# A change to a kernel

A Trainium2 kernel in raw Bass. Each change is traced through the code before it is run; then its result is given, and at the end why.

## The reference

~~~python
import numpy as np
import jax
import jax.numpy as jnp
def _softmax(x, axis=-1):
    return jax.nn.softmax(x, axis=axis)
def _gelu(x):
    return jax.nn.gelu(x, approximate=True)
def _silu(x):
    return jax.nn.silu(x)
def _sigmoid(x):
    return jax.nn.sigmoid(x)
def _layernorm(x, axis=-1, eps=1e-05):
    m = jnp.mean(x, axis=axis, keepdims=True)
    v = jnp.var(x, axis=axis, keepdims=True)
    return (x - m) / jnp.sqrt(v + eps)
def _scatter_add(tgt, idx, src, axis=0):
    return tgt.at[idx].add(src)
def _segment_sum(src, seg, n):
    return jax.ops.segment_sum(src, seg, n)
kernel_name = 'mk_adaln_ffn_d1_seqx_r8_d6c93b'
def setup_inputs(seed: int=0):
    np.random.seed(seed)
    _w = jnp.asarray
    def _rec_inputs():
        import jax
        import jax.numpy as jnp
        _rk = jax.random.key(seed)
        x = -7.109e-05 + 0.9999 * jax.random.normal(jax.random.fold_in(_rk, 1), (8, 128, 128), jnp.float32)
        _lenS = 128 - jax.random.randint(jax.random.fold_in(_rk, 7), (8,), 0, max(1, 128 // 4) + 1, jnp.int32)
        _lenS2 = 128 - jax.random.randint(jax.random.fold_in(_rk, 8), (8,), 0, max(1, 128 // 4) + 1, jnp.int32)
        itok_B_0_8 = jax.random.randint(jax.random.fold_in(_rk, 11), (8,), 0, 9, jnp.int32)
        return (x, itok_B_0_8)
    x, itok_B_0_8 = _rec_inputs()
    def _L0_cond_setup():
        import jax, jax.numpy as jnp
        import numpy as np
        LN_EPS = 1e-05
        key = jax.random.key(seed)
        ks = jax.random.split(key, 8)
        B, S, H, A, L = (32, 256, 128, 32, 10)
        return {'hidden_states': jax.random.normal(ks[0], (B, S, H), dtype=jnp.float32), 'language_ids': jax.random.randint(ks[1], (B,), 0, L, dtype=jnp.int64), 'W1': jax.random.normal(ks[2], (L, H, A), dtype=jnp.float32) * (1.0 / np.sqrt(H)), 'b1': jnp.zeros((L, A), dtype=jnp.float32), 'W2': jax.random.normal(ks[3], (L, A, H), dtype=jnp.float32) * (1.0 / np.sqrt(A)), 'b2': jnp.zeros((L, H), dtype=jnp.float32), 'gamma': jnp.ones((L, H), dtype=jnp.float32), 'beta': jnp.zeros((L, H), dtype=jnp.float32)}
    _L0_cond_all = _L0_cond_setup()
    _L0_cond_in = {k: v for k, v in _L0_cond_all.items() if k in ('W1', 'b1', 'W2', 'b2', 'gamma', 'beta')}
    del _L0_cond_all
    def _L0_ffn_setup():
        import jax, jax.numpy as jnp
        import numpy as np
        S, B, D, FF, E = (128, 2, 128, 256, 8)
        key = jax.random.key(seed)
        ks = jax.random.split(key, 8)
        s = 0.02
        return {'hidden_states': jax.random.normal(ks[0], (S, B, D), dtype=jnp.float32), 'router_w': jax.random.normal(ks[1], (E, D), dtype=jnp.float32) * s, 'expert_gate': jax.random.normal(ks[2], (E, D, FF), dtype=jnp.float32) * s, 'expert_up': jax.random.normal(ks[3], (E, D, FF), dtype=jnp.float32) * s, 'expert_down': jax.random.normal(ks[4], (E, FF, D), dtype=jnp.float32) * s, 'shared_gate': jax.random.normal(ks[5], (D, FF), dtype=jnp.float32) * s, 'shared_up': jax.random.normal(ks[6], (D, FF), dtype=jnp.float32) * s, 'shared_down': jax.random.normal(ks[7], (FF, D), dtype=jnp.float32) * s}
    _L0_ffn_all = _L0_ffn_setup()
    _L0_ffn_in = {k: v for k, v in _L0_ffn_all.items() if k in ('router_w', 'expert_gate', 'expert_up', 'expert_down', 'shared_gate', 'shared_up', 'shared_down')}
    del _L0_ffn_all
    return {'x': x, 'itok_B_0_8': itok_B_0_8, 'L0_cond_W1': _L0_cond_in['W1'], 'L0_cond_b1': _L0_cond_in['b1'], 'L0_cond_W2': _L0_cond_in['W2'], 'L0_cond_b2': _L0_cond_in['b2'], 'L0_cond_gamma': _L0_cond_in['gamma'], 'L0_cond_beta': _L0_cond_in['beta'], 'L0_ffn_router_w': _L0_ffn_in['router_w'], 'L0_ffn_expert_gate': _L0_ffn_in['expert_gate'], 'L0_ffn_expert_up': _L0_ffn_in['expert_up'], 'L0_ffn_expert_down': _L0_ffn_in['expert_down'], 'L0_ffn_shared_gate': _L0_ffn_in['shared_gate'], 'L0_ffn_shared_up': _L0_ffn_in['shared_up'], 'L0_ffn_shared_down': _L0_ffn_in['shared_down']}
def reference(x, itok_B_0_8, L0_cond_W1, L0_cond_b1, L0_cond_W2, L0_cond_b2, L0_cond_gamma, L0_cond_beta, L0_ffn_router_w, L0_ffn_expert_gate, L0_ffn_expert_up, L0_ffn_expert_down, L0_ffn_shared_gate, L0_ffn_shared_up, L0_ffn_shared_down):
    import jax
    import jax.numpy as jnp
    def _L0_cond_ref(hidden_states, language_ids, W1, b1, W2, b2, gamma, beta):
        import jax, jax.numpy as jnp
        import numpy as np
        LN_EPS = 1e-05
        w1 = W1[language_ids]
        w2 = W2[language_ids]
        h = jnp.einsum('bsh,bha->bsa', hidden_states, w1) + b1[language_ids][:, None, :]
        h = jax.nn.relu(h)
        adapted = jnp.einsum('bsa,bah->bsh', h, w2) + b2[language_ids][:, None, :]
        x = hidden_states + adapted
        mean = jnp.mean(x, axis=-1, keepdims=True)
        var = jnp.mean(jnp.square(x - mean), axis=-1, keepdims=True)
        normed = (x - mean) * jax.lax.rsqrt(var + LN_EPS)
        return normed * gamma[language_ids][:, None, :] + beta[language_ids][:, None, :]
    def _L0_ffn_ref(hidden_states, router_w, expert_gate, expert_up, expert_down, shared_gate, shared_up, shared_down):
        import jax, jax.numpy as jnp
        import numpy as np
        S, B, D, FF, E = (128, 2, 128, 256, 8)
        seq, bs, d = hidden_states.shape
        n_experts = expert_gate.shape[0]
        x = hidden_states.reshape(-1, d)
        logits = jnp.einsum('td,ed->te', x, router_w)
        top_logit = jnp.max(logits, axis=-1)
        top_idx = jnp.argmax(logits, axis=-1)
        score = jax.nn.sigmoid(top_logit)
        onehot = jax.nn.one_hot(top_idx, n_experts, dtype=x.dtype)
        xs = x * score[:, None]
        g = jnp.einsum('td,edf->etf', xs, expert_gate)
        u = jnp.einsum('td,edf->etf', xs, expert_up)
        h = jax.nn.silu(g) * u
        eo = jnp.einsum('etf,efd->etd', h, expert_down)
        moe_out = jnp.einsum('te,etd->td', onehot, eo)
        sh = jax.nn.silu(x @ shared_gate) * (x @ shared_up) @ shared_down
        return (moe_out + sh).reshape(seq, bs, d)
    x = x + _L0_ffn_ref(_L0_cond_ref(x, itok_B_0_8, L0_cond_W1, L0_cond_b1, L0_cond_W2, L0_cond_b2, L0_cond_gamma, L0_cond_beta), L0_ffn_router_w, L0_ffn_expert_gate, L0_ffn_expert_up, L0_ffn_expert_down, L0_ffn_shared_gate, L0_ffn_shared_up, L0_ffn_shared_down)
    return x
_drawn_inputs = setup_inputs
def setup_inputs(seed=0):
    import zlib
    import numpy as np
    out = dict(_drawn_inputs(seed))
    spreads = {'L0_cond_b1': (0.0, 0.8),
     'L0_cond_b2': (0.0, 0.8),
     'L0_cond_gamma': (1.0, 0.6),
     'L0_cond_beta': (0.0, 0.8)}
    factors = {'L0_cond_W1': 8.0,
     'L0_cond_W2': 8.0,
     'L0_ffn_router_w': 8.0,
     'L0_ffn_expert_gate': 8.0,
     'L0_ffn_expert_up': 8.0,
     'L0_ffn_expert_down': 8.0,
     'L0_ffn_shared_gate': 6.311,
     'L0_ffn_shared_up': 6.285,
     'L0_ffn_shared_down': 6.283}
    for name, (base, spread) in spreads.items():
        noise = np.random.default_rng([zlib.crc32(name.encode()), seed]).standard_normal(out[name].shape)
        drawn = base * np.exp(spread * noise) if base else spread * noise
        out[name] = jnp.asarray(drawn.astype(out[name].dtype))
    for name, factor in factors.items():
        out[name] = (out[name] * factor).astype(out[name].dtype)
    return out
~~~

## The kernel

This version passes the check below. Parts that the changes do not touch are left out, as marked.

~~~python
from contextlib import ExitStack
import concourse.bass as bass
from concourse import mybir
from concourse.alu_op_type import AluOpType as ALU
P = 128
F32 = mybir.dt.float32
BF16 = mybir.dt.bfloat16
I32 = mybir.dt.int32
U32 = mybir.dt.uint32
ACT = mybir.ActivationFunctionType
AX_X = mybir.AxisListType.X
LN_EPS = 1e-5
def adaln_moe_kernel(nc, x, ids, w1rw, w2b2, lang_vecs, shared_w, expert_w, out):
    S, B, H = x.shape
    A1, L, _ = w2b2.shape
    A = A1 - 1
    E = expert_w.shape[1]
    K2 = 2
    FF = K2 * P
    T = B * S
    assert S == P and H == P and shared_w.shape[1] == 2 * FF + K2 * H
    GROUPS = 2
    GB = B // GROUPS
    OVER = (T - P) // P
    TILES = E + OVER
    RARE = 4
    FIRST, KEPT, USED = 0, E, 2 * E
    AGAIN = 2 * E + 1
    ALL = AGAIN + E
    COUNT = ALL + 1
    ROW = H + 1
    NO_TOKEN = 4 * T
    slots_x = nc.dram_tensor("slots_x", (TILES * P, ROW), F32, kind="Internal").ap()
    slots_r = nc.dram_tensor("slots_r", (TILES * P, H), F32, kind="Internal").ap()
    out_rows = out.rearrange("b s h -> (b s) h")
    with ExitStack() as ctx:
        def sb(name, shape, dt=F32):
            return ctx.enter_context(nc.sbuf_tensor(name, shape, dt))
        def sem(name):
            return ctx.enter_context(nc.semaphore(name))
        bank = [ctx.enter_context(nc.psum_tensor(f"bank{i}", [P, 512], F32)) for i in range(8)]
        ident = sb("ident", [P, P])
        tri = sb("tri", [P, P], BF16)
        ones = sb("ones", [P, P], BF16)
        rev = sb("rev", [P, E])
        home = sb("home", [P, E])
# ... lines 47 to 54 left out
        lang_no = sb("lang_no", [P, 1])
        empty_row = sb("empty_row", [P, ROW])
        x_tok = sb("x_tok", [P, B, H])
        ids_sb = sb("ids_sb", [L, B], I32)
# ... lines 59 to 94 left out
        table = sb("table", [P, AGAIN])
        slot = sb("slot", [P, B], U32)
        starts = sb("starts", [1, E])
        starts_kept = sb("starts_kept", [1, E])
        past = sb("past", [1, OVER, 2, E - 1])
        past_sum = sb("past_sum", [1, OVER])
        own = sb("own", [1, OVER])
        over_ex_f = sb("over_ex_f", [1, OVER])
        over_size = sb("over_size", [1, 1], I32)
        over_ex = sb("over_ex", [1, OVER], I32)
        x_rows = sb("x_rows", [P, B, ROW])
        sg = sb("sg", [P, 2, 512])
        hs = sb("hs", [P, K2, T])
        r_rows = sb("r_rows", [P, B, H])
        slot_x = sb("slot_x", [P, TILES, ROW])
        slot_r = sb("slot_r", [P, TILES, H])
        exT = sb("exT", [P, 2, P])
        eg = sb("eg", [P, 2, FF])
        eh = sb("eh", [P, 3, FF])
        ehT = sb("ehT", [P, 2, K2, P])
        y = sb("y", [P, TILES, H])
        x_in = [sem(f"x_in{i}") for i in range(GROUPS)]
        ids_in, vec_in, w1_in, w2_in = sem("ids_in"), sem("vec_in"), sem("w1_in"), sem("w2_in")
        sh_in, ex_in = sem("sh_in"), sem("ex_in")
        pool_const, dve_const, warm_set = sem("pool_const"), sem("dve_const"), sem("warm_set")
        lang_hot_done, params_ps, params_done = sem("lang_hot_done"), sem("params_ps"), sem("params_done")
        w1_even, w1_odd = sem("w1_even"), sem("w1_odd")
        xT_ps, xT_act, xT_dve = sem("xT_ps"), sem("xT_act"), sem("xT_dve")
        hT_ps, hT_act, hT_dve, v_ps = sem("hT_ps"), sem("hT_act"), sem("hT_dve"), sem("v_ps")
        stats_done, mv_done, std_done = sem("stats_done"), sem("mv_done"), sem("std_done")
        rstd_done, z_bias_done = sem("rstd_done"), sem("z_bias_done")
        z_act, z_dve, zT_ps, nT_act, nT_dve = sem("z_act"), sem("z_dve"), sem("zT_ps"), sem("nT_act"), sem("nT_dve")
        logits_ps, top_done, tanh_done, score_done = sem("logits_ps"), sem("top_done"), sem("tanh_done"), sem("score_done")
        is_top_done, ranked_done, first_done, hot_done = sem("is_top_done"), sem("ranked_done"), sem("first_done"), sem("hot_done")
        score_pool = sem("score_pool")
        count_ps, over_n_done, pos_ps, shift_ps = sem("count_ps"), sem("over_n_done"), sem("pos_ps"), sem("shift_ps")
        home_hot_done, place_hot_done, at_home_done = sem("home_hot_done"), sem("place_hot_done"), sem("at_home_done")
        table_done, near_done, at_near_done = sem("table_done"), sem("near_done"), sem("at_near_done")
        beyond_done, far_done, at_last_done, slot_done = sem("beyond_done"), sem("far_done"), sem("at_last_done"), sem("slot_done")
        starts_step, over_ex_done = sem("starts_step"), sem("over_ex_done")
        n_ps, scaled = sem("n_ps"), sem("scaled")
        fill_x, fill_r, x_out, r_out = sem("fill_x"), sem("fill_r"), sem("x_out"), sem("r_out")
        sg_ps, su_ps, sg_done, hs_done = sem("sg_ps"), sem("su_ps"), sem("sg_done"), sem("hs_done")
        sd_ps, r_done = sem("sd_ps"), sem("r_done")
        PIECES = [(E, E + 1), (E + 1, E + RARE), (0, 3), (3, E), (E + RARE, TILES)]
        slot_x_in = [sem(f"slot_x_in{i}") for i in range(len(PIECES))]
        slot_r_in = [sem(f"slot_r_in{i}") for i in range(len(PIECES))]
        class Run:
            def __init__(self, name, tiles, lag, copied):
                self.lag = lag
                self.copied = copied
                self.tiles = tiles
                self.n = len(tiles)
                self.over = sum(t >= E for t in tiles)
                self.exT_ps, self.exT_done = sem(f"{name}_exT_ps"), sem(f"{name}_exT_done")
                self.gu_ps, self.eg_done, self.eh_done = sem(f"{name}_gu_ps"), sem(f"{name}_eg_done"), sem(f"{name}_eh_done")
                self.ehT_ps, self.ehT_done = sem(f"{name}_ehT_ps"), sem(f"{name}_ehT_done")
                self.y_ps, self.y_copied = sem(f"{name}_y_ps"), sem(f"{name}_y_copied")
                self.y_done, self.y_out = sem(f"{name}_y_done"), sem(f"{name}_y_out")
        rare = Run("rare", list(range(E + RARE, TILES)), lag=2, copied=1)
        main = Run("main", list(range(E, E + RARE)) + list(range(E)), lag=7, copied=8)
        def rare_in_use(engine):
            engine.wait_ge(over_ex_done, 2)
            return engine.value_load(over_size[0:1, 0:1], min_val=0, max_val=P * OVER) > P * RARE
        def piece_of(j):
            return next(i for i, (a, b) in enumerate(PIECES) if a <= j < b)
        WARM, VEC = 4, 5
        N_ROWS, NUM, TABLE = 6, 2, 3
        X_T = (0, 1, 0, 0)
        SH_BANKS = [(0, 1), (7, 5)]
        SH_Y = (4, 6, 2, 7)
        EX_X, EX_GU, EX_H, EX_Y = (2, 5), (0, 1), (4, 7), (3, 6)
        def pair(g, odd):
            return slice(g * GB + odd, (g + 1) * GB, 2)
        PAIRS = (0, 2, 1, 3, 4, 6, 5, 7)
        def pair_no(b):
            return 2 * (b // GB) + b % 2 + 1
        def h_place(b):
            at = (b % GB) // 2
            return bank[6 + b % 2][0:A, at * S:(at + 1) * S]
        def v_place(b):
            at = (b % GB) // 2
            return bank[(2, 3, 4, 5)[2 * (b // GB) + b % 2]][:, at * H:(at + 1) * H]
        def z_place(b):
            return bank[(0, 1, 6, 7, 7, 5, 4, 2)[b]][:, 0:S]
        numbers_ps = bank[NUM][:, 0:GB * E]
        def sh_y_place(b):
            return bank[SH_Y[b % len(SH_Y)]][:, 0:H]
        HT_ACT = (0, 2, 4, 6, 5, 7)
        HT_DVE = (1, 3)
        NT_DVE = (0, 4, 6)
        NT_ACT = (1, 2, 3, 5, 7)
        def relu_done(b):
            return (hT_dve, HT_DVE.index(b) + 1) if b in HT_DVE else (hT_act, HT_ACT.index(b) + 1)
        Z_ORDER = (0, 1, 2, 3, 4, 6, 5, 7)
        def zT_ready(b):
            return zT_ps, Z_ORDER.index(b) + 1
        def z_done(b):
            return (z_act if b % 2 else z_dve, b // 2 + 1)
        def nT_done(b):
            return (nT_dve, NT_DVE.index(b) + 1) if b in NT_DVE else (nT_act, NT_ACT.index(b) + 1)
        def load_numbers(engine, row, n, high):
            values = []
            for i in range(0, n, 4):
                regs = [engine.alloc_register(f"{row.name}_{k}") for k in range(i, min(i + 4, n))]
                engine.reg_load(regs, row[0:1, i:i + len(regs)])
                values += [engine.snap(r, min_val=0, max_val=high) for r in regs]
            return values
        block = ctx.enter_context(nc.Block())
        @block.sync
        def _(sp):
            sp.dma_start(x_tok[:, 0:GB, :], x[:, 0:GB, :]).then_inc(x_in[0], 16)
            sp.dma_start(vec_rows[:], lang_vecs).then_inc(vec_in, 16)
            sp.dma_start(w2_all[:], w2b2).then_inc(w2_in, 16)
            sp.dma_start(sh_w[:], shared_w).then_inc(sh_in, 16)
            sp.wait_ge(dve_const, 3)
            sp.dma_start(slots_x.rearrange("(j p) w -> p j w", p=P),
                         empty_row[:].unsqueeze(1).to_broadcast([P, TILES, ROW])).then_inc(fill_x, 16)
            sp.dma_start(ex_w[:, 0:E // 2, :], expert_w[:, 0:E // 2, :]).then_inc(ex_in, 16)
            sp.dma_start(ex_w[:, E // 2:E, :], expert_w[:, E // 2:E, :]).then_inc(ex_in, 16)
            sp.dma_start(slots_r.rearrange("(j p) h -> p j h", p=P),
                         empty_row[:, 0:H].unsqueeze(1).to_broadcast([P, TILES, H])).then_inc(fill_r, 16)
            sp.wait_ge(x_out, 16 * B)
            for i, (a, b) in enumerate(PIECES):
                sp.dma_start(slot_x[:, a:b, :], slots_x[a * P:b * P, :].rearrange("(j p) w -> p j w", p=P)
                             ).then_inc(slot_x_in[i], 16)
            sp.wait_ge(r_out, 16 * B)
            for i, (a, b) in enumerate(PIECES):
                sp.dma_start(slot_r[:, a:b, :], slots_r[a * P:b * P, :].rearrange("(j p) h -> p j h", p=P)
                             ).then_inc(slot_r_in[i], 16)
            sp.wait_ge(slot_x_in[-1], 16)
            sp.wait_ge(slot_r_in[-1], 16)
            with sp.If(rare_in_use(sp)):
                sp.wait_ge(rare.y_out, 16 * rare.n)
            sp.wait_ge(main.y_out, 16 * main.n)
        @block.gpsimd
        def _(pool):
            nc.gpsimd.memset(ident[:], 0.0).then_inc(pool_const, 1)
            pool.wait_ge(pool_const, 1)
            nc.gpsimd.affine_select(out=ident[:], in_=ident[:], compare_op=ALU.not_equal, fill=1.0, base=0,
                                    pattern=[[-1, P]], channel_multiplier=1).then_inc(pool_const, 1)
            nc.gpsimd.iota(lang_no[:], [[0, 1]], base=0, channel_multiplier=1,
                           allow_small_or_imprecise_dtypes=True).then_inc(pool_const, 1)
            pool.wait_ge(ids_in, 16)
            lang = load_numbers(nc.gpsimd, ids_sb, B, L - 1)
            pool.wait_ge(w1_in, 16)
            for b in range(0, B, 2):
                nc.gpsimd.tensor_copy(w1_sel[:, b:b + 1, :], w1_all[:, bass.ds(lang[b], 1), :]).then_inc(w1_even, 1)
            nc.gpsimd.memset(tri[:], 1.0).then_inc(pool_const, 1)
            nc.gpsimd.memset(from_first[:, FIRST:E], float(P)).then_inc(pool_const, 1)
            nc.gpsimd.memset(from_first[:, KEPT:KEPT + E], 0.0).then_inc(pool_const, 1)
            nc.gpsimd.memset(from_first[:, USED:USED + 1], float(P)).then_inc(pool_const, 1)
            nc.gpsimd.memset(from_first[:, AGAIN:ALL], -float(P)).then_inc(pool_const, 1)
            nc.gpsimd.memset(from_all[:], float(P)).then_inc(pool_const, 1)
            pool.wait_ge(pool_const, 9)
            nc.gpsimd.affine_select(out=tri[:], in_=tri[:], compare_op=ALU.is_gt, fill=0.0, base=0,
                                    pattern=[[1, P]], channel_multiplier=-1).then_inc(pool_const, 1)
# ... lines 252 to 256 left out
            nc.gpsimd.affine_select(out=from_first[:, AGAIN:ALL], in_=from_first[:, AGAIN:ALL], compare_op=ALU.is_gt,
                                    fill=float(P), base=0, pattern=[[1, E]], channel_multiplier=-1).then_inc(pool_const, 1)
            pool.wait_ge(pool_const, 13)
            nc.gpsimd.affine_select(out=from_first[:, AGAIN:ALL], in_=from_first[:, AGAIN:ALL],
                                    compare_op=ALU.not_equal, fill=0.0, base=0, pattern=[[1, E]],
# ... lines 262 to 264 left out
            nc.gpsimd.iota(rev[:], [[-1, E]], base=E, channel_multiplier=0,
                           allow_small_or_imprecise_dtypes=True).then_inc(pool_const, 1)
            nc.gpsimd.iota(home[:], [[P, E]], base=0, channel_multiplier=0,
                           allow_small_or_imprecise_dtypes=True).then_inc(pool_const, 1)
            nc.gpsimd.iota(behind[:], [[-P, E]], base=P * (E - 1), channel_multiplier=0,
                           allow_small_or_imprecise_dtypes=True).then_inc(pool_const, 1)
            nc.gpsimd.iota(thresholds[:], [[P, OVER]], base=P, channel_multiplier=0,
                           allow_small_or_imprecise_dtypes=True).then_inc(pool_const, 1)
            nc.gpsimd.iota(bounds[:], [[P, OVER], [-P, E - 1]], base=P * (E - 2), channel_multiplier=0,
                           allow_small_or_imprecise_dtypes=True).then_inc(pool_const, 1)
            nc.gpsimd.iota(steps[:], [[P, OVER]], base=0, channel_multiplier=0,
                           allow_small_or_imprecise_dtypes=True).then_inc(pool_const, 1)
            nc.gpsimd.iota(x_rows[:, :, H].bitcast(I32), [[P, B]], base=0, channel_multiplier=1).then_inc(pool_const, 1)
            pool.wait_ge(tanh_done, 1)
            nc.gpsimd.tensor_scalar(score[:, 0:GB], half_tanh[:, 0:GB], 0.5, 0.5, ALU.mult, ALU.add
                                    ).then_inc(score_pool, 1)
            pool.wait_ge(pool_const, 22)
            pool.wait_ge(fill_x, 16)
            for b in range(B):
                pool.wait_ge(slot_done, b // GB + 1)
                pool.wait_ge(scaled, b + 1)
                nc.gpsimd.indirect_dma_start(
                    out=slots_x, out_offset=bass.IndirectOffsetOnAxis(ap=slot[:, b:b + 1], axis=0),
                    in_=x_rows[:, b, :], in_offset=None).then_inc(x_out, 16)
            pool.wait_ge(fill_r, 16)
            for b in range(B):
                pool.wait_ge(r_done, b + 1)
                nc.gpsimd.indirect_dma_start(
                    out=slots_r, out_offset=bass.IndirectOffsetOnAxis(ap=slot[:, b:b + 1], axis=0),
                    in_=r_rows[:, b, :], in_offset=None).then_inc(r_out, 16)
            def tiles_out(run):
                for i, tile in enumerate(run.tiles):
                    pool.wait_ge(slot_x_in[piece_of(tile)], 16)
                    pool.wait_ge(run.y_done, i + 1)
                    nc.gpsimd.indirect_dma_start(
                        out=out_rows,
                        out_offset=bass.IndirectOffsetOnAxis(ap=slot_x[:, tile, H:H + 1].bitcast(U32), axis=0),
                        in_=y[:, tile, :], in_offset=None, bounds_check=T - 1, oob_is_err=False,
                    ).then_inc(run.y_out, 16)
            with nc.gpsimd.If(rare_in_use(nc.gpsimd)):
                tiles_out(rare)
            tiles_out(main)
        @block.tensor
        def _(pe):
            def keep_warm(bk, n, blocks=4):
                for _ in range(n):
                    nc.tensor.matmul(bank[bk][:, 0:blocks * P], warm[:], warm[:].unsqueeze(1).to_broadcast([P, blocks, P]),
                                     start=True, stop=True)
            def turn_tokens(g):
                pe.wait_ge(x_in[g], 16)
                for b in range(g * GB, (g + 1) * GB):
                    half = 2 * g + (b % GB) // 2
                    at = b % 2 if g == 0 else b % GB
                    last = nc.tensor.transpose(bank[X_T[half]][:, at * S:(at + 1) * S], x_tok[:, b, :], ident[:])
                    if b % 2:
                        last.then_inc(xT_ps, 1)
            def start_v(g):
                for odd in range(2):
                    nc.tensor.matmul(bank[2 + 2 * g + odd][:, 0:2 * H], ident[:], x_tok[:, pair(g, odd), :],
                                     start=True, stop=False, skip_group_check=True)
            def adapter_down(g):
                for b in PAIRS[g * GB:(g + 1) * GB]:
                    if g:
                        pe.wait_ge(xT_act, 2)
                    else:
                        pe.wait_ge(xT_act if b < 2 else xT_dve, 1)
                    pe.wait_ge(w1_odd if b % 2 else w1_even, b // 2 + 1)
                    last = nc.tensor.matmul(h_place(b), w1_sel[:, b, :], xT[:, b, :], start=True, stop=True)
                    if b % GB >= 2:
                        last.then_inc(hT_ps, 1)
            def adapter_up(b):
                pe.wait_ge(*relu_done(b))
                last = nc.tensor.matmul(v_place(b), hT[:, b, :], w2_all[:, bass.ds(lang[b], 1), :], start=False,
                                        stop=(b % GB >= 2), skip_group_check=True)
                if b % GB >= 2:
                    last.then_inc(v_ps, 1)
# ... lines 341 to 382 left out
            def shared_up(i, u, first=0, end=GB):
# ... lines 384 to 389 left out
                if end == GB:
                    last.then_inc(su_ps if u else sg_ps, 1)
            def shared_down(b):
                pe.wait_ge(hs_done, K2 * (b // GB + 1))
# ... lines 394 to 397 left out
                if b >= len(SH_Y):
                    pe.wait_ge(r_done, b - len(SH_Y) + 1)
                for k in range(K2):
                    last = nc.tensor.matmul(sh_y_place(b), hs[:, k, b * S:(b + 1) * S],
# ... lines 402 to 404 left out
            def turn_n(g):
                if g:
                    pe.wait_ge(scaled, GB)
                for b in range(g * GB, (g + 1) * GB):
                    last = nc.tensor.transpose(bank[N_ROWS][:, (b % GB) * H:(b % GB + 1) * H], nT[:, b, :], ident[:])
                last.then_inc(n_ps, 1)
            def count(g):
                pe.wait_ge(hot_done, g + 1)
                for b in range(g * GB, (g + 1) * GB):
                    last = nc.tensor.matmul(bank[TABLE][0:E, COUNT:COUNT + 1], hot[:, b, :], ones[:, 0:1],
                                            start=False, stop=False, skip_group_check=True)
                last.then_inc(count_ps, 1)
# ... lines 417 to 463 left out
            def expert_tiles(run, expert):
                def turn_x(i):
                    pe.wait_ge(slot_x_in[piece_of(run.tiles[i])], 16)
                    if i >= 2:
                        pe.wait_ge(run.exT_done, i - 1)
                    nc.tensor.transpose(bank[EX_X[i % 2]][:, 0:P], slot_x[:, run.tiles[i], 0:H], ident[:]
                                        ).then_inc(run.exT_ps, 1)
                def gate_up(i):
                    pe.wait_ge(run.exT_done, i + 1)
                    if i >= 2:
                        pe.wait_ge(run.eh_done, i - 1)
                    if i < run.over:
                        last = nc.tensor.matmul(bank[EX_GU[i % 2]][:], exT[:, i % 2, :],
                                                ex_w[:, bass.ds(expert[i], 1), 0:2 * FF], start=True, stop=True)
                    else:
                        for k in range(2 * K2):
                            last = nc.tensor.matmul(bank[EX_GU[i % 2]][:, k * P:(k + 1) * P],
                                                    ex_w[:, expert[i], k * P:(k + 1) * P], exT[:, i % 2, :],
                                                    start=True, stop=True)
                    last.then_inc(run.gu_ps, 1)
                def turn_h(i):
                    pe.wait_ge(run.eh_done, i + 1)
                    if i >= 2:
                        pe.wait_ge(run.ehT_done, i - 1)
                    for k in range(K2):
                        last = nc.tensor.transpose(bank[EX_H[i % 2]][:, k * P:(k + 1) * P],
                                                   eh[:, i % 3, k * P:(k + 1) * P], ident[:])
                    last.then_inc(run.ehT_ps, 1)
                def down(i):
                    if i < run.over:
                        pe.wait_ge(run.ehT_done, i + 1)
                    else:
                        pe.wait_ge(run.eh_done, i + 1)
                    if i >= 2:
                        pe.wait_ge(*((run.y_copied, i - 1) if i - 2 < run.copied else (run.y_done, i - 1)))
                    for k in range(K2):
                        hidden = ehT[:, i % 2, k, :] if i < run.over else eh[:, i % 3, k * P:(k + 1) * P]
                        last = nc.tensor.matmul(bank[EX_Y[i % 2]][:, 0:H], hidden,
                                                ex_w[:, bass.ds(expert[i], 1), 2 * FF + k * H:2 * FF + (k + 1) * H],
                                                start=(k == 0), stop=(k == K2 - 1))
                    last.then_inc(run.y_ps, 1)
                turn_x(0)
                for i in range(run.n + 2):
                    if i + 1 < run.n:
                        turn_x(i + 1)
                    if i - 2 >= run.over:
                        down(i - 2)
                    if i < run.n:
                        gate_up(i)
                    if 0 <= i - 2 < run.over:
                        down(i - 2)
                    if 1 <= i <= run.over:
                        turn_h(i - 1)
            pe.wait_ge(r_done, B)
            pe.wait_ge(ex_in, 32)
            with nc.tensor.If(rare_used):
                expert_tiles(rare, expert[RARE:])
                pe.wait_ge(rare.y_done, rare.n)
            expert_tiles(main, expert[:RARE] + list(range(E)))
        @block.scalar
        def _(act):
            act.dma_start(ids_sb[:], ids.rearrange("(a b) -> a b", a=1).to_broadcast([L, B])).then_inc(ids_in, 16)
            act.dma_start(w1_rw[:], w1rw).then_inc(w1_in, 16)
            act.dma_start(x_tok[:, GB:B, :], x[:, GB:B, :]).then_inc(x_in[1], 16)
            act.wait_ge(warm_set, 2)
            nc.scalar.activation(std[:, 0:1], eps[:], ACT.Sqrt)
            def relu(b):
                act.wait_ge(hT_ps, pair_no(b))
                nc.scalar.activation(hT[0:A, b, :], h_place(b), ACT.Relu, bias=params[0:A, b:b + 1]
                                     ).then_inc(hT_act, 1)
            def deviation(g):
                act.wait_ge(mv_done, (g + 1) * GB)
                nc.scalar.activation(std[:, g * GB:(g + 1) * GB], mv[:, g * GB:(g + 1) * GB, 1], ACT.Sqrt, bias=eps[:]
                                     ).then_inc(std_done, 1)
            def normalize(b):
                act.wait_ge(z_bias_done, b // GB + 1)
                nc.scalar.activation(z[:, b, :], v_place(b), ACT.Identity, scale=rstd[:, b:b + 1],
                                     bias=z_bias[:, b:b + 1]).then_inc(z_act, 1)
            def affine(b):
                act.wait_ge(*zT_ready(b))
                nc.scalar.activation(nT[:, b, :], z_place(b), ACT.Identity, scale=params[:, B + b:B + b + 1],
                                     bias=params[:, 2 * B + b:2 * B + b + 1]).then_inc(nT_act, 1)
            def half_tanhs(g):
                act.wait_ge(top_done, g + 1)
                nc.scalar.activation(half_tanh[:, g * GB:(g + 1) * GB], top[:, g * GB:(g + 1) * GB], ACT.Tanh, scale=0.5
                                     ).then_inc(tanh_done, 1)
            def gate_silu(i):
                act.wait_ge(sg_ps, i + 1)
                if i >= 2:
                    act.wait_ge(hs_done, i - 1)
                nc.scalar.activation(sg[:, i % 2, :], bank[SH_BANKS[i % K2][0]][:], ACT.Silu).then_inc(sg_done, 1)
            def scale_rows(b):
                act.wait_ge(n_ps, b // GB + 1)
                act.wait_ge(score_done if b // GB else score_pool, 1)
                nc.scalar.activation(x_rows[:, b, 0:H], bank[N_ROWS][:, (b % GB) * H:(b % GB + 1) * H],
                                     ACT.Copy, scale=score[:, b:b + 1]).then_inc(scaled, 1)
# ... lines 560 to 575 left out
            deviation(1)
            act.wait_ge(std_done, GROUPS)
            nc.scalar.activation(half_tanh[:, B - 1:B], eps[:], ACT.Silu)
            half_tanhs(0)
# ... lines 580 to 592 left out
            def expert_tiles(run):
                def x_evacuate(i):
                    act.wait_ge(run.exT_ps, i + 1)
                    if i >= 2:
                        act.wait_ge(run.gu_ps, i - 1)
                    nc.scalar.activation(exT[:, i % 2, :], bank[EX_X[i % 2]][:, 0:P], ACT.Copy).then_inc(run.exT_done, 1)
                def h_evacuate(i):
                    act.wait_ge(run.ehT_ps, i + 1)
                    if i >= 2:
                        act.wait_ge(run.y_ps, i - 1)
                    nc.scalar.activation(ehT[:, i % 2, :, :], bank[EX_H[i % 2]][:, 0:FF], ACT.Copy).then_inc(run.ehT_done, 1)
                x_evacuate(0)
                for i in range(run.n + 1):
                    if i + 1 < run.n:
                        x_evacuate(i + 1)
                    if i < run.n:
                        act.wait_ge(run.gu_ps, i + 1)
                        if i >= 2:
                            act.wait_ge(run.eh_done, i - 1)
                        nc.scalar.activation(eg[:, i % 2, :], bank[EX_GU[i % 2]][:, 0:FF], ACT.Silu
                                             ).then_inc(run.eg_done, 1)
                    if 1 <= i <= run.over:
                        h_evacuate(i - 1)
            with nc.scalar.If(rare_in_use(nc.scalar)):
                expert_tiles(rare)
                act.wait_ge(rare.eh_done, rare.n)
            expert_tiles(main)
        @block.vector
        def _(dve):
            nc.vector.memset(warm[:], 0.0).then_inc(warm_set, 1)
            nc.vector.memset(eps[:], LN_EPS).then_inc(warm_set, 1)
            nc.vector.memset(hT[A:A + 1, :, :], 1.0).then_inc(dve_const, 1)
            nc.vector.memset(empty_row[:], 0.0).then_inc(dve_const, 1)
            dve.wait_ge(dve_const, 2)
            nc.vector.memset(empty_row[:, H:ROW].bitcast(I32), NO_TOKEN).then_inc(dve_const, 1)
            nc.vector.memset(ones[:], 1.0).then_inc(dve_const, 1)
            dve.wait_ge(ids_in, 16)
            dve.wait_ge(pool_const, 3)
            nc.vector.tensor_scalar(lang_hot[:], ids_sb[:], lang_no[0:L, :], None, ALU.is_equal).then_inc(lang_hot_done, 1)
            lang = load_numbers(nc.vector, ids_sb, B, L - 1)
            dve.wait_ge(w1_in, 16)
            def select_w1(b):
                nc.vector.tensor_copy(w1_sel[:, b:b + 1, :], w1_all[:, bass.ds(lang[b], 1), :]).then_inc(w1_odd, 1)
            def relu(b):
                dve.wait_ge(hT_ps, pair_no(b))
                nc.vector.tensor_scalar(hT[0:A, b, :], h_place(b), params[0:A, b:b + 1], 0.0,
                                        ALU.add, ALU.max).then_inc(hT_dve, 1)
            def statistics(b):
                dve.wait_ge(v_ps, pair_no(b))
                nc.vector.bn_stats(stats[:, b, :], v_place(b)).then_inc(stats_done, 1)
            def mean_var(b):
                dve.wait_ge(stats_done, PAIRS.index(b) + 1)
                nc.vector.bn_aggr(mv[:, b, :], stats[:, b, :]).then_inc(mv_done, 1)
            def deviation(g):
                dve.wait_ge(std_done, g + 1)
                nc.vector.reciprocal(rstd[:, g * GB:(g + 1) * GB], std[:, g * GB:(g + 1) * GB]).then_inc(rstd_done, 1)
            def bias_of_z(g):
                dve.wait_ge(rstd_done, g + 1)
                nc.vector.scalar_tensor_tensor(out=z_bias[:, g * GB:(g + 1) * GB], in0=mv[:, g * GB:(g + 1) * GB, 0],
                                               scalar=-1.0, in1=rstd[:, g * GB:(g + 1) * GB],
                                               op0=ALU.mult, op1=ALU.mult).then_inc(z_bias_done, 1)
            def normalize(b):
                dve.wait_ge(rstd_done, b // GB + 1)
                nc.vector.tensor_scalar(z[:, b, :], v_place(b), mv[:, b, 0:1], rstd[:, b:b + 1],
                                        ALU.subtract, ALU.mult).then_inc(z_dve, 1)
            def affine(b):
                dve.wait_ge(*zT_ready(b))
                dve.wait_ge(params_done, 2)
                nc.vector.tensor_scalar(nT[:, b, :], z_place(b), params[:, B + b:B + b + 1],
                                        params[:, 2 * B + b:2 * B + b + 1], ALU.mult, ALU.add).then_inc(nT_dve, 1)
            select_w1(1)
            select_w1(3)
# ... lines 665 to 687 left out
            def shared_hidden(i):
                g, k = i // K2, i % K2
                dve.wait_ge(sg_done, i + 1)
                dve.wait_ge(su_ps, i + 1)
                nc.vector.tensor_tensor(hs[:, k, g * GB * S:(g + 1) * GB * S], sg[:, i % 2, :], bank[SH_BANKS[k][1]][:],
                                        ALU.mult).then_inc(hs_done, 1)
            def residual(b):
                dve.wait_ge(sd_ps, b + 1)
                nc.vector.tensor_tensor(r_rows[:, b, :], sh_y_place(b), x_tok[:, b, :], ALU.add).then_inc(r_done, 1)
            def of(g, t):
                return t[:, g * GB:(g + 1) * GB]
            def numbers(g):
                return numbers_ps.rearrange("p (b e) -> p b e", b=GB)
            def every_batch(row):
                return row.unsqueeze(1).to_broadcast([P, GB, E])
            def find_top(g):
                dve.wait_ge(logits_ps, g + 1)
                nc.vector.tensor_reduce(of(g, top), numbers(g), AX_X, ALU.max).then_inc(top_done, 1)
            def find_is_top(g):
                dve.wait_ge(top_done, g + 1)
                nc.vector.tensor_tensor(of(g, is_top), numbers(g), of(g, top).unsqueeze(2).to_broadcast([P, GB, E]),
                                        ALU.is_equal).then_inc(is_top_done, 1)
            def find_ranked(g):
                dve.wait_ge(is_top_done, g + 1)
                nc.vector.tensor_tensor(of(g, ranked), of(g, is_top), every_batch(rev[:]), ALU.mult).then_inc(ranked_done, 1)
            def find_first(g):
                dve.wait_ge(ranked_done, g + 1)
                nc.vector.tensor_reduce(of(g, first), of(g, ranked), AX_X, ALU.max).then_inc(first_done, 1)
            def find_hot(g):
                dve.wait_ge(first_done, g + 1)
                nc.vector.tensor_tensor(of(g, hot), of(g, ranked), of(g, first).unsqueeze(2).to_broadcast([P, GB, E]),
                                        ALU.is_equal).then_inc(hot_done, 1)
            def find_over_n(g):
                dve.wait_ge(count_ps, g + 1)
                if g:
                    dve.wait_ge(over_n_done, g)
                nc.vector.tensor_scalar(over_k[:], thresholds[:], bank[TABLE][0:E, COUNT:COUNT + 1], None, ALU.is_lt,
                                        ALU.add, accum_out=over_n[:, g:g + 1]).then_inc(over_n_done, 1)
            def find_home_hot(g):
                dve.wait_ge(hot_done, g + 1)
                nc.vector.tensor_tensor(of(g, home_hot), of(g, hot), every_batch(home[:]), ALU.mult).then_inc(home_hot_done, 1)
            def find_place_hot(g):
                dve.wait_ge(pos_ps, g + 1)
                nc.vector.tensor_tensor(of(g, place_hot), numbers(g), of(g, hot), ALU.mult).then_inc(place_hot_done, 1)
            def find_at_home(g):
                dve.wait_ge(home_hot_done, g + 1)
                dve.wait_ge(place_hot_done, g + 1)
                nc.vector.tensor_tensor(of(g, at_home), of(g, place_hot), of(g, home_hot), ALU.add).then_inc(at_home_done, 1)
            def find_slot(g):
                dve.wait_ge(at_last_done, g + 1)
                with nc.allow_low_precision(reason="whole numbers below 2**11"):
                    nc.vector.tensor_reduce(of(g, slot), of(g, at_last), AX_X, ALU.add).then_inc(slot_done, 1)
            dve.wait_ge(pool_const, 22)
            find_top(0)
# ... lines 742 to 756 left out
            dve.wait_ge(at_home_done, 1)
            nc.vector.tensor_tensor(of(0, at_last), of(0, near), of(0, at_home), ALU.add).then_inc(at_last_done, 1)
            find_slot(0)
            nc.vector.tensor_copy(table[:], bank[TABLE][:, 0:AGAIN]).then_inc(table_done, 1)
# ... lines 761 to 773 left out
            dve.wait_ge(tanh_done, 2)
            nc.vector.tensor_scalar(of(1, score), of(1, half_tanh), 0.5, 0.5, ALU.mult, ALU.add).then_inc(score_done, 1)
            dve.wait_ge(place_hot_done, 2)
            dve.wait_ge(table_done, 1)
# ... lines 778 to 789 left out
            dve.wait_ge(at_home_done, 2)
            nc.vector.tensor_tensor(at_near[:], of(1, near), of(1, at_home), ALU.add).then_inc(at_near_done, 1)
            dve.wait_ge(far_done, 1)
            dve.wait_ge(at_near_done, 1)
            nc.vector.tensor_tensor(of(1, at_last), far[:], at_near[:], ALU.add).then_inc(at_last_done, 1)
            find_slot(1)
            shared_hidden(1)
# ... lines 797 to 802 left out
            dve.wait_ge(starts_step, 3)
            nc.vector.tensor_tensor(starts[:], starts_kept[:], bank[TABLE][0:1, AGAIN:ALL], ALU.add).then_inc(starts_step, 1)
            dve.wait_ge(starts_step, 4)
            nc.vector.tensor_tensor(past[:, :, 1, :], starts[:, 1:E].unsqueeze(1).to_broadcast([1, OVER, E - 1]),
                                    bounds[:], ALU.is_le).then_inc(starts_step, 1)
            dve.wait_ge(starts_step, 5)
            nc.vector.tensor_reduce(past_sum[:], past[:].rearrange("p j k e -> p j (k e)"), AX_X, ALU.add
                                    ).then_inc(starts_step, 1)
            dve.wait_ge(starts_step, 6)
# ... lines 812 to 816 left out
            shared_hidden(3)
            for b in range(B):
                residual(b)
            def expert_tiles(run):
                def gated(i):
                    dve.wait_ge(run.eg_done, i + 1)
                    if i >= 3:
                        dve.wait_ge(run.ehT_ps if i - 3 < run.over else run.y_ps, i - 2)
                    nc.vector.tensor_tensor(eh[:, i % 3, :], eg[:, i % 2, :], bank[EX_GU[i % 2]][:, FF:2 * FF],
                                            ALU.mult).then_inc(run.eh_done, 1)
                def y_copy(i):
                    dve.wait_ge(run.y_ps, i + 1)
                    nc.vector.tensor_copy(y[:, run.tiles[i], :], bank[EX_Y[i % 2]][:, 0:H]).then_inc(run.y_copied, 1)
                def add_r(i):
                    tile = run.tiles[i]
                    dve.wait_ge(run.y_copied, i + 1)
                    dve.wait_ge(slot_r_in[piece_of(tile)], 16)
                    nc.vector.tensor_tensor(y[:, tile, :], y[:, tile, :], slot_r[:, tile, :], ALU.add
                                            ).then_inc(run.y_done, 1)
                def y_finish(i):
                    tile = run.tiles[i]
                    dve.wait_ge(run.y_ps, i + 1)
                    dve.wait_ge(slot_r_in[piece_of(tile)], 16)
                    nc.vector.tensor_tensor(y[:, tile, :], bank[EX_Y[i % 2]][:, 0:H], slot_r[:, tile, :], ALU.add
                                            ).then_inc(run.y_done, 1)
                for i in range(run.n + 2):
                    if i >= 2:
                        (y_copy if i - 2 < run.copied else y_finish)(i - 2)
                    if i < run.n:
                        gated(i)
                    if i >= run.lag:
                        for k in range(3 * (i - run.lag), min(3 * (i - run.lag) + 3, run.copied)):
                            add_r(k)
            with nc.vector.If(rare_in_use(nc.vector)):
                expert_tiles(rare)
            expert_tiles(main)
def kernel(**inputs):
    import numpy as _np
    import concourse.bacc as _bacc
    from concourse import mybir as _mybir
    from concourse.bass_utils import run_bass_kernel_spmd as _run
    a = {name: _np.asarray(value) for name, value in inputs.items()}
    L, H, A = a["L0_cond_W1"].shape
    E, _, FF = a["L0_ffn_expert_gate"].shape
    down = a["L0_ffn_expert_down"].reshape(E, FF // H, H, H).transpose(2, 0, 1, 3).reshape(H, E, FF // H * H)
    packed = {
        "x": a["x"].transpose(1, 0, 2),
        "ids": a["itok_B_0_8"],
        "w1rw": _np.concatenate([a["L0_cond_W1"].transpose(1, 0, 2).reshape(H, L * A), a["L0_ffn_router_w"].T], axis=1),
        "w2b2": _np.concatenate([a["L0_cond_W2"].transpose(1, 0, 2), a["L0_cond_b2"][None]], axis=0),
        "lang_vecs": _np.concatenate([a["L0_cond_b1"], a["L0_cond_gamma"], a["L0_cond_beta"]], axis=1),
        "shared_w": _np.concatenate([a["L0_ffn_shared_gate"], a["L0_ffn_shared_up"],
                                     a["L0_ffn_shared_down"].reshape(FF // H, H, H).transpose(1, 0, 2).reshape(H, FF)],
                                    axis=1),
        "expert_w": _np.concatenate([a["L0_ffn_expert_gate"].transpose(1, 0, 2),
                                     a["L0_ffn_expert_up"].transpose(1, 0, 2), down], axis=2),
# ... lines 873 to 875 left out
    for name, value in packed.items():
        value = _np.ascontiguousarray(value)
        arrays[f"in_{name}_dram"] = value
        args.append(nc.dram_tensor(f"in_{name}_dram", value.shape, _mybir.dt.from_np(value.dtype), kind="ExternalInput").ap())
    out = nc.dram_tensor("out_dram", a["x"].shape, _mybir.dt.float32, kind="ExternalOutput").ap()
# ... lines 881 to 884 left out
~~~

## The check

Each version is built for the chip and then run in the instruction-level simulator with its race detector on. The run must end, and the outputs must be finite and agree with the reference within bounds. A version can fail by a data race, a semaphore race, a deadlock, NaN or inf, wrong values, a read of memory that it has not written, or a refusal by the build. The simulator fills memory that was never written with NaN and refuses most reads of bytes that still belong to an earlier tile.

## Change 1, to the kernel above

~~~diff
--- before.py
+++ after.py
@@ -133,7 +133,7 @@
         beyond_done, far_done, at_last_done, slot_done = sem("beyond_done"), sem("far_done"), sem("at_last_done"), sem("slot_done")
         starts_step, over_ex_done = sem("starts_step"), sem("over_ex_done")
         n_ps, scaled = sem("n_ps"), sem("scaled")
-        fill_x, fill_r, x_out, r_out = sem("fill_x"), sem("fill_r"), sem("x_out"), sem("r_out")
+        fill_x, x_out, r_out = sem("fill_x"), sem("x_out"), sem("r_out")
         sg_ps, su_ps, sg_done, hs_done = sem("sg_ps"), sem("su_ps"), sem("sg_done"), sem("hs_done")
         sd_ps, r_done = sem("sd_ps"), sem("r_done")
         PIECES = [(E, E + 1), (E + 1, E + RARE), (0, 3), (3, E), (E + RARE, TILES)]
@@ -212,8 +212,6 @@
                          empty_row[:].unsqueeze(1).to_broadcast([P, TILES, ROW])).then_inc(fill_x, 16)
             sp.dma_start(ex_w[:, 0:E // 2, :], expert_w[:, 0:E // 2, :]).then_inc(ex_in, 16)
             sp.dma_start(ex_w[:, E // 2:E, :], expert_w[:, E // 2:E, :]).then_inc(ex_in, 16)
-            sp.dma_start(slots_r.rearrange("(j p) h -> p j h", p=P),
-                         empty_row[:, 0:H].unsqueeze(1).to_broadcast([P, TILES, H])).then_inc(fill_r, 16)
             sp.wait_ge(x_out, 16 * B)
             for i, (a, b) in enumerate(PIECES):
                 sp.dma_start(slot_x[:, a:b, :], slots_x[a * P:b * P, :].rearrange("(j p) w -> p j w", p=P)
@@ -286,7 +284,6 @@
                 nc.gpsimd.indirect_dma_start(
                     out=slots_x, out_offset=bass.IndirectOffsetOnAxis(ap=slot[:, b:b + 1], axis=0),
                     in_=x_rows[:, b, :], in_offset=None).then_inc(x_out, 16)
-            pool.wait_ge(fill_r, 16)
             for b in range(B):
                 pool.wait_ge(r_done, b + 1)
                 nc.gpsimd.indirect_dma_start(
~~~

### Trace

1. The diff, hunk by hunk.
 - Hunk 1 drops the semaphore `fill_r` from its declaration line.
 - Hunk 2 drops the sync-queue DMA that writes `empty_row[:, 0:H]`, broadcast over TILES, into all of the DRAM tensor `slots_r`, with its `.then_inc(fill_r, 16)`.
 - Hunk 3 drops `pool.wait_ge(fill_r, 16)` before the scatter of `r_rows` into `slots_r`.

2. Names and counts. The printed uses of `fill_r` were the declaration, one increment and one wait, and all three go together. `fill_x` keeps its increment and its `pool.wait_ge(fill_x, 16)`. No remaining printed wait needs the removed increment, so no hang comes from this. `empty_row` still feeds the `slots_x` fill after `sp.wait_ge(dve_const, 3)`.

3. Did the removed wait order anything else? It ordered the zero fill before the scatters, and the fill is gone. The scatters still wait `r_done >= b + 1`. Their index `slot[:, b:b + 1]` was already covered on this queue by `pool.wait_ge(slot_done, b // GB + 1)` in the x loop: 1 for b = 0..3, 2 for b = 4..7. The sync queue reads `slots_r` after `sp.wait_ge(r_out, 16 * B)`, that is 128, which is the sum of all eight scatters. Only the full count lets it through, so every scatter has landed. The Trainium skill's DMA page says that the full increment means the data landed. No race opens.

4. Who now writes `slots_r`? With T = 8 * 128 = 1024 and E = 8, OVER = (1024 - 128) / 128 = 7 and TILES = 15. The tensor has 15 * 128 = 1920 rows of 128 floats. The scatters write one row per token: b = 0 writes 128 rows, b = 4 another 128, b = 7 the last 128, so at most 1024 rows in all. At least 896 rows have no writer, whatever the routing gives. `slots_r` is `kind="Internal"`, so no input fills it either.

5. Who reads those rows? The loop over `PIECES` reads (8, 9), (9, 12), (0, 3), (3, 8), (12, 15), with `slots_r[a * P:b * P, :]`. These are 1 + 3 + 3 + 5 + 3 = 15 tiles, so all 1920 rows are read. The first trip reads rows 1024 to 1151, the third rows 0 to 383, the last rows 1536 to 1919. The reads are outside the `If`, so even the rare pieces are loaded unconditionally. At least 896 unwritten rows are therefore read on every run. Under the check such memory holds NaN.

6. Is the garbage consumed by compute? `main` has tiles 8, 9, 10, 11 and then 0..7, so n = 12, with `copied=8`. `add_r(0)` reads `slot_r[:, 8, :]`, a middle one `add_r(5)` reads tile 1, and `y_finish(11)` reads tile 7. Main covers 12 * 128 = 1536 rows against at most 1024 written, so at least 512 unwritten rows enter a vector add. The empty rows' own `y` is finite, because their `slot_x` row is the zero fill, but the sum with `slot_r` is NaN in `y`.

7. Would the output rows be harmed? Empty slots keep NO_TOKEN = 4096 in column H from the surviving `fill_x` write. `tiles_out` uses `bounds_check=T - 1`, 1023, with `oob_is_err=False`, so these rows are dropped. Rows of real tokens carry their own scattered residual, and the add is elementwise, so it does not mix partitions. The final output would be finite and right in arithmetic. This protects the result, but neither the load in step 5 nor the add in step 6.

8. Remaining places. `slots_x` is unaffected. No tile, bank or shape grows, so space is unchanged. The sync queue merely reaches `sp.wait_ge(x_out, 16 * B)` sooner, and that still waits for 128.

9. Weighing. The semaphores and ordering hold. What remains is certain on every schedule: the load of `slots_r` into `slot_r` takes DRAM rows that nothing has written, and its first piece already holds such rows unless tile 8 is full. NaN in `y` follows later through `add_r`. The read is met before the arithmetic, so the forecast is a failure by a read of unwritten memory. The same fault reported as NaN on the way is the near alternative, and a pass would need both to be tolerated because the bounds check hides the rows.

Verdict before the run: it reads memory that it has not written, or goes out of bounds (chance of passing: 10 in 100).

### Result

The version produced NaN or inf.

~~~text
NonfiniteError: slots_r has 11136 nan elements, 22.65625%
~~~

## Why change 1 failed

Another version passed the same check. Against the failing version (the hunks that bear on the fault; 2 others are left out):

~~~diff
--- before.py
+++ after.py
@@ -31,7 +31,6 @@
     ROW = H + 1
     NO_TOKEN = 4 * T
     slots_x = nc.dram_tensor("slots_x", (TILES * P, ROW), F32, kind="Internal").ap()
-    slots_r = nc.dram_tensor("slots_r", (TILES * P, H), F32, kind="Internal").ap()
     out_rows = out.rearrange("b s h -> (b s) h")
     with ExitStack() as ctx:
         def sb(name, shape, dt=F32):
@@ -107,7 +106,6 @@
         hs = sb("hs", [P, K2, T])
         r_rows = sb("r_rows", [P, B, H])
         slot_x = sb("slot_x", [P, TILES, ROW])
-        slot_r = sb("slot_r", [P, TILES, H])
         exT = sb("exT", [P, 2, P])
         eg = sb("eg", [P, 2, FF])
         eh = sb("eh", [P, 3, FF])
@@ -216,12 +210,11 @@
             for i, (a, b) in enumerate(PIECES):
                 sp.dma_start(slot_x[:, a:b, :], slots_x[a * P:b * P, :].rearrange("(j p) w -> p j w", p=P)
                              ).then_inc(slot_x_in[i], 16)
-            sp.wait_ge(r_out, 16 * B)
-            for i, (a, b) in enumerate(PIECES):
-                sp.dma_start(slot_r[:, a:b, :], slots_r[a * P:b * P, :].rearrange("(j p) h -> p j h", p=P)
-                             ).then_inc(slot_r_in[i], 16)
+            for g in range(GROUPS):
+                sp.wait_ge(r_done, (g + 1) * GB)
+                sp.dma_start(out[g * GB:(g + 1) * GB].rearrange("b s h -> s b h"), r_rows[:, g * GB:(g + 1) * GB, :]
+                             ).then_inc(r_out, 16)
             sp.wait_ge(slot_x_in[-1], 16)
-            sp.wait_ge(slot_r_in[-1], 16)
             with sp.If(rare_in_use(sp)):
                 sp.wait_ge(rare.y_out, 16 * rare.n)
             sp.wait_ge(main.y_out, 16 * main.n)
@@ -284,12 +277,8 @@
                 nc.gpsimd.indirect_dma_start(
                     out=slots_x, out_offset=bass.IndirectOffsetOnAxis(ap=slot[:, b:b + 1], axis=0),
                     in_=x_rows[:, b, :], in_offset=None).then_inc(x_out, 16)
-            for b in range(B):
-                pool.wait_ge(r_done, b + 1)
-                nc.gpsimd.indirect_dma_start(
-                    out=slots_r, out_offset=bass.IndirectOffsetOnAxis(ap=slot[:, b:b + 1], axis=0),
-                    in_=r_rows[:, b, :], in_offset=None).then_inc(r_out, 16)
             def tiles_out(run):
+                pool.wait_ge(r_out, 16 * GROUPS)
                 for i, tile in enumerate(run.tiles):
                     pool.wait_ge(slot_x_in[piece_of(tile)], 16)
                     pool.wait_ge(run.y_done, i + 1)
@@ -297,7 +286,7 @@
                         out=out_rows,
                         out_offset=bass.IndirectOffsetOnAxis(ap=slot_x[:, tile, H:H + 1].bitcast(U32), axis=0),
                         in_=y[:, tile, :], in_offset=None, bounds_check=T - 1, oob_is_err=False,
-                    ).then_inc(run.y_out, 16)
+                        compute_op=ALU.add).then_inc(run.y_out, 16)
             with nc.gpsimd.If(rare_in_use(nc.gpsimd)):
                 tiles_out(rare)
             tiles_out(main)
@@ -823,27 +812,12 @@
                                             ALU.mult).then_inc(run.eh_done, 1)
                 def y_copy(i):
                     dve.wait_ge(run.y_ps, i + 1)
-                    nc.vector.tensor_copy(y[:, run.tiles[i], :], bank[EX_Y[i % 2]][:, 0:H]).then_inc(run.y_copied, 1)
-                def add_r(i):
-                    tile = run.tiles[i]
-                    dve.wait_ge(run.y_copied, i + 1)
-                    dve.wait_ge(slot_r_in[piece_of(tile)], 16)
-                    nc.vector.tensor_tensor(y[:, tile, :], y[:, tile, :], slot_r[:, tile, :], ALU.add
-                                            ).then_inc(run.y_done, 1)
-                def y_finish(i):
-                    tile = run.tiles[i]
-                    dve.wait_ge(run.y_ps, i + 1)
-                    dve.wait_ge(slot_r_in[piece_of(tile)], 16)
-                    nc.vector.tensor_tensor(y[:, tile, :], bank[EX_Y[i % 2]][:, 0:H], slot_r[:, tile, :], ALU.add
-                                            ).then_inc(run.y_done, 1)
+                    nc.vector.tensor_copy(y[:, run.tiles[i], :], bank[EX_Y[i % 2]][:, 0:H]).then_inc(run.y_done, 1)
                 for i in range(run.n + 2):
                     if i >= 2:
-                        (y_copy if i - 2 < run.copied else y_finish)(i - 2)
+                        y_copy(i - 2)
                     if i < run.n:
                         gated(i)
-                    if i >= run.lag:
-                        for k in range(3 * (i - run.lag), min(3 * (i - run.lag) + 3, run.copied)):
-                            add_r(k)
             with nc.vector.If(rare_in_use(nc.vector)):
                 expert_tiles(rare)
             expert_tiles(main)
~~~

The deleted DMA was the only writer of the rows of `slots_r` that receive no token. The tensor has 15 * 128 = 1920 rows, and the eight scatters write 1024, so 896 stay unwritten and hold the simulator's NaN. The `PIECES` loop in `block.sync` still loads all of them after `sp.wait_ge(r_out, 16 * B)`.

The message fits one such load: 11136 / 0.2265625 = 49152 elements, or 384 rows of 128, with 11136 / 128 = 87 rows unwritten. Three pieces have three tiles each. The message does not name one; (9, 12) or (0, 3) is likely. The one-tile piece (8, 9) comes first, and since its count is not the one reported, it was probably full.

The deciding rule comes from the check's text and the message: unwritten memory is NaN, and a plain DMA load of it as float32, like that of `slots_r` here, is reported.

The repair is a cure. It removes `slots_r`, its scatter, its load and the add of `slot_r`. The residual goes from `r_rows` straight to `out`, and after `pool.wait_ge(r_out, 16 * GROUPS)` the expert rows are added with `compute_op=ALU.add`.

By the code a chip would not be harmed (not run): stale rows meet only an elementwise add, and their outputs carry `NO_TOKEN` = 4096, above the bound 1023, so they are dropped.

The trace in hindsight. The cause was found. Steps 4 and 5 decided it: 1920 rows read, at most 1024 written, no other writer. Step 9 ranked the load of unwritten rows first and named NaN as the near alternative; the message reports it as NaN, at the source tensor `slots_r`, before any use in `add_r`. So the kind of failure that step 9 and the verdict put first was the wrong one, though the load was the right place. The recounts hold: 896 rows unwritten in all, at least 512 within the main tiles, and 128 for the `r_out` wait, the sum of eight scatters. Step 9's condition "unless tile 8 is full" is consistent with the message, whose 384-row total is not the 128 rows of the first piece. The doubt whether the bounds check would let the version pass is settled: it protects `out`, not the load. No step rested on left-out lines.

To carry over. When a change drops the fill of a scattered-to DRAM buffer, count the rows written against the rows later loaded. A bounds check that discards the extra rows at the output does not stop this checker at the load.
